# A change to a kernel

A Trainium2 kernel in raw Bass. Each change is traced through the code before it is run; then its result is given, and at the end why.

## The inputs

From the reference program:

~~~python
kernel_name = 'mk_seq_preln_d1_jaxref_r8_dc0886'
_drawn_inputs = setup_inputs
def setup_inputs(seed: int=0):
    np.random.seed(seed)
    _w = jnp.asarray
    def _L0_attn_setup():
        import jax, jax.numpy as jnp
        import numpy as np
        B, L, D = (2, 256, 128)
        H, HD = (16, 64)
        LD = 32
        key = jax.random.key(seed)
        ks = jax.random.split(key, 6)
        s = lambda fan_in: 1.0 / np.sqrt(fan_in)
        x_bld = jax.random.normal(ks[0], (B, L, D), dtype=jnp.float32)
        Wq = jax.random.normal(ks[1], (D, H, HD), dtype=jnp.float32) * s(D)
        Wkv_down = jax.random.normal(ks[2], (D, LD), dtype=jnp.float32) * s(D)
        Wk_up = jax.random.normal(ks[3], (LD, H, HD), dtype=jnp.float32) * s(LD)
        Wv_up = jax.random.normal(ks[4], (LD, H, HD), dtype=jnp.float32) * s(LD)
        Wout = jax.random.normal(ks[5], (H, HD, D), dtype=jnp.float32) * s(H * HD)
        return {'x_bld': x_bld, 'Wq': Wq, 'Wkv_down': Wkv_down, 'Wk_up': Wk_up, 'Wv_up': Wv_up, 'Wout': Wout}
    _L0_attn_in = _L0_attn_setup()
    def _L0_ffn_setup():
        import jax, jax.numpy as jnp
        import numpy as np
        TEMPERATURE = 0.5
        CAPACITY_FACTOR = 1.25
        TOP_K = 1
        key = jax.random.key(seed)
        ks = jax.random.split(key, 5)
        B, S, D, H, E = (4, 256, 128, 256, 8)
        s = 0.02
        return {'x': jax.random.normal(ks[0], (B, S, D), jnp.float32), 'gate_w': jax.random.normal(ks[1], (E, D), jnp.float32) * s, 'gate_b': jnp.zeros((E,), jnp.float32), 'rms_w': jnp.ones((E,), jnp.float32), 'w1': jax.random.normal(ks[2], (E, D, H), jnp.float32) * s, 'b1': jnp.zeros((E, H), jnp.float32), 'w2': jax.random.normal(ks[3], (E, H, D), jnp.float32) * s, 'b2': jnp.zeros((E, D), jnp.float32)}
    _L0_ffn_in = _L0_ffn_setup()
    _d = {'L0_attn_x_bld': _L0_attn_in['x_bld'], 'L0_attn_Wq': _L0_attn_in['Wq'], 'L0_attn_Wkv_down': _L0_attn_in['Wkv_down'], 'L0_attn_Wk_up': _L0_attn_in['Wk_up'], 'L0_attn_Wv_up': _L0_attn_in['Wv_up'], 'L0_attn_Wout': _L0_attn_in['Wout'], 'L0_ffn_gate_w': _L0_ffn_in['gate_w'], 'L0_ffn_gate_b': _L0_ffn_in['gate_b'], 'L0_ffn_rms_w': _L0_ffn_in['rms_w'], 'L0_ffn_w1': _L0_ffn_in['w1'], 'L0_ffn_b1': _L0_ffn_in['b1'], 'L0_ffn_w2': _L0_ffn_in['w2'], 'L0_ffn_b2': _L0_ffn_in['b2']}
    _x0 = _d['L0_attn_x_bld']
    _d['L0_attn_x_bld'] = jax.random.normal(jax.random.fold_in(jax.random.key(seed), 1), (32, 256, 128), dtype=_x0.dtype)
    del _x0
    return _d
def setup_inputs(seed=0):
    import zlib
    import numpy as np
    out = dict(_drawn_inputs(seed))
    spreads = {'L0_ffn_gate_b': (0.0, 0.1),
     'L0_ffn_rms_w': (1.0, 0.2),
     'L0_ffn_b1': (0.0, 0.1),
     'L0_ffn_b2': (0.0, 0.1)}
    factors = {}
    for name, (base, spread) in spreads.items():
        noise = np.random.default_rng([zlib.crc32(name.encode()), seed]).standard_normal(out[name].shape)
        drawn = base * np.exp(spread * noise) if base else spread * noise
        out[name] = jnp.asarray(drawn.astype(out[name].dtype))
    for name, factor in factors.items():
        out[name] = (out[name] * factor).astype(out[name].dtype)
    return out
~~~

## The kernel

This version passes the check below. Parts that the changes do not touch are left out, as marked.

~~~python
import concourse.bass as bass
from concourse import mybir
from contextlib import ExitStack
def preln_block(nc, x, Wq, Wkv, Wk_up, Wv_up, Wout, gate_w, gate_b, rms_w, w1, b1, w2, b2, out):
    F32, F32R, BF16 = mybir.dt.float32, mybir.dt.float32r, mybir.dt.bfloat16
    ALU, ACT, AX = mybir.AluOpType, mybir.ActivationFunctionType, mybir.AxisListType
    B, L, D = x.shape
    _, H, HD = Wq.shape
    C = Wkv.shape[1]
    E, _, FH = w1.shape
    P = 128
    G = P // C
    NG = H // G
    QT = L // P
    NT = B * QT
    NBUF = 3
    PR = 6
    HC = E * FH // P
# ... lines 19 to 25 left out
    KS = 3 * C
# ... lines 27 to 31 left out
    with keep:
        def sem(name):
            return keep.enter_context(nc.semaphore(name))
        def sb(name, shape, dt=F32):
            return keep.enter_context(nc.sbuf_tensor(name, shape, dt))
# ... lines 37 to 41 left out
        ident = sb("ident", [P, P])
        neg_ident = sb("neg_ident", [P, P], F32R)
        w1_raw = sb("w1_raw", [P, E, FH])
        w2_raw = sb("w2_raw", [P, HC, D])
        banks = [keep.enter_context(nc.psum_tensor(f"bank{i}", [P, 512], F32)) for i in range(2)]
        SA = keep.enter_context(nc.psum_tensor("scores_q", [P, 3, 512], F32))
        SB_ = keep.enter_context(nc.psum_tensor("scores_k", [P, 3, 512], F32))
        Qs = [sb(f"Qstack{i}", [P, H, L], F32R) for i in range(NBUF)]
        Ls = [sb(f"Lstack{i}", [P, L], F32R) for i in range(NBUF)]
        Ln = [sb(f"latent{i}", [P, QT, C], F32) for i in range(NBUF)]
        Pr = [sb(f"probs{i}", [P, PG + G * P], F32) for i in range(PR)]
        xn = sb("xn", [P, QT, D], F32)
        xnT = sb("xnT", [P, L], F32)
        xT_hi = sb("xT_hi", [P, L], F32R)
        xT_lo = sb("xT_lo", [P, L], F32R)
        q_hi = sb("q_hi", [P, NG, L], F32R)
        q_lo = sb("q_lo", [P, NG, L], F32R)
        qmax = sb("qmax", [P, H, QT], F32)
        m_hi = sb("m_hi", [H * QT, P], F32R)
        m_lo = sb("m_lo", [H * QT, P], F32R)
# ... lines 62 to 66 left out
        wk_sb = Pr[1][0:C, 0:H * HD]
        wv_sb = Pr[2][0:C, 0:H * HD]
        wo_sb = Pr[3][:, 0:H * HD].rearrange("p (g o) -> p g o", o=D)
        wqT = Pr[4][:, 0:H * HD].rearrange("p (g d) -> p g d", d=D)
# ... lines 71 to 77 stand in the diff
        mask = sb("mask", [P, L])
        one_t = sb("one_t", [P, NG, C], F32)
        neg_half = sb("neg_half", [P, SQ], F32)
        x_in = [sem(f"x_in{i}") for i in range(5)]
        wq_in, wk_in, wo_in, lat_in, ffn_in = sem("wq_in"), sem("wk_in"), sem("wo_in"), sem("lat_in"), sem("ffn_in")
        consts, zeroed = sem("consts"), sem("zeroed")
        ones_set, selects_begun = sem("ones_set"), sem("selects_begun")
        k_zeroed, wT_ready, wT_copied, v_copied = sem("k_zeroed"), sem("wT_ready"), sem("wT_copied"), sem("v_copied")
        A_ready, A_copied, vo_ready, vo_copied = sem("A_ready"), sem("A_copied"), sem("vo_ready"), sem("vo_copied")
        var_ready, rstd_done = sem("var_ready"), sem("rstd_done")
        maxima_begun = sem("maxima_begun")
        stats_done, aggr_done = sem("stats_done"), sem("aggr_done")
# ... lines 90 to 95 stand in the diff
        m_stacked = [sem(f"m_stacked{i}") for i in range(NBUF)]
        scores_ready, max_done = sem("scores_ready"), sem("max_done")
        mT_ready, mhi_done, m_done = sem("mT_ready"), sem("mhi_done"), sem("m_done")
        scoresT_ready, exp_done, masked, summed = sem("scoresT_ready"), sem("exp_done"), sem("masked"), sem("summed")
        o_ready, o_copied, d_ready, rden_done = sem("o_ready"), sem("o_copied"), sem("d_ready"), sem("rden_done")
        on_done, out_ready, x1_done, stats2_done = sem("on_done"), sem("out_ready"), sem("x1_done"), sem("stats2_done")
# ... lines 102 to 109 left out
        def columns(t, k):
            return t[:, 2 * k:2 * k + 2, :].rearrange("p a q -> p (a q)")
# ... lines 112 to 115 left out
        def later(b, k):
            return not isinstance(b, int) or b >= k
        def turn(r, u, k):
            return r + (u + k) // NBUF, (u + k) % NBUF
# ... lines 120 to 129 left out
        b1_rows = sb("b1_rows", [HC, P], F32)
        b1_col = sb("b1_col", [P, HC], F32)
        gw = sb("gw", [E, D], F32)
        gw_parts = sb("gw_parts", [P, 2, E], F32R)
        gate_rows = sb("gate_rows", [1, 2, E], F32)
        b2_rows = sb("b2_rows", [E, D], F32)
        ones = sb("ones", [E, P], F32)
        gate_bc = sb("gate_bc", [P, 2, E], F32)
        zero_col, gelu_of_zero = sb("zero_col", [P, 1]), sb("gelu_of_zero", [P, 1])
        b2_col = sb("b2_col", [D, 1], F32)
# ... lines 140 to 149 left out
        z = sb("z", [P, CT, E], F32)
        ez = sb("ez", [P, CT, E], F32)
        zmax = sb("zmax", [P, CT], F32)
# ... lines 153 to 159 stand in the diff
        b1_in, gw_in, b2_in = sem("b1_in"), sem("gw_in"), sem("b2_in")
        small_ready, gwh_done, small_done, w_hi_done, w_lo_done = [sem(n_) for n_ in
            ("small_ready", "gwh_done", "small_done", "w_hi_done", "w_lo_done")]
        st2 = sb("st2", [P, CT, 6], F32)
        st2_done, aggrs_begun = sem("st2_done"), sem("aggrs_begun")
        fv = sem("fv")
        var_done, rstd2_done, xn2_done, xT2_ready, xhi_done, xlo_done = [sem(n_) for n_ in
            ("var_done", "rstd2_done", "xn2_done", "xT2_ready", "xhi_done", "xlo_done")]
        lg_ready, ms_done, rms_done, z_done, ez_done, norm_done = [sem(n_) for n_ in
            ("lg_ready", "ms_done", "rms_done", "z_done", "ez_done", "norm_done")]
        up_ready, hhi_done, hid_done, hlo_done, down_done = [sem(n_) for n_ in
# ... lines 171 to 181 left out
        def after(c, k):
            return not isinstance(c, int) or c >= k
        with nc.Block() as block:
            @block.sync
            def _(sp):
                sp.dma_start(X[:, 0:FIRST, :], x_tiles[:, 0:FIRST, :]).then_inc(x_in[0], 16)
                sp.dma_start(wq_sb, Wq.rearrange("d h k -> d (h k)")).then_inc(wq_in, 16)
                sp.dma_start(wk_sb, Wk_up.rearrange("c h k -> c (h k)")).then_inc(wk_in, 16)
                sp.dma_start(wv_sb, Wv_up.rearrange("c h k -> c (h k)")).then_inc(wk_in, 16)
                sp.dma_start(X[:, FIRST:SQ, :], x_tiles[:, FIRST:SQ, :]).then_inc(x_in[1], 16)
                sp.dma_start(wo_sb, Wout.rearrange("(g a) k o -> (a k) g o", a=2)).then_inc(wo_in, 16)
                for n in range(1, 4):
                    sp.dma_start(X[:, SQ * n:SQ * n + SQ, :], x_tiles[:, SQ * n:SQ * n + SQ, :]).then_inc(x_in[n + 1], 16)
                sp.dma_start(w1_raw[:, :, :], w1.rearrange("e d f -> d e f")).then_inc(ffn_in, 16)
                sp.dma_start(w2_raw[:, :, :], w2.rearrange("e (a p) d -> p (e a) d", p=P)).then_inc(ffn_in, 16)
                sp.dma_start(gw[:, :], gate_w).then_inc(gw_in, 16)
                sp.dma_start(gate_rows[:, 0, :], gate_b.rearrange("(o e) -> o e", o=1)).then_inc(gw_in, 16)
                sp.dma_start(gate_rows[:, 1, :], rms_w.rearrange("(o e) -> o e", o=1)).then_inc(gw_in, 16)
# ... lines 200 to 221 stand in the diff
                    sp.wait_ge(y_done, c + 1)
                    sp.dma_start(out_tiles[:, bass.ds(c * CT, CT), :], y[u][:, :, :]).then_inc(stored[u], 16)
                chunks(sp, chunk_step)
                for u in range(2):
                    sp.wait_ge(stored[u], 16 * (NC // 2))
            @block.gpsimd
            def _(pool):
                pool.memset(ident[:, :], 0.0).then_inc(zeroed, 1)
# ... lines 230 to 249 left out
                def low_xT(b):
                    pool.wait_ge(xT_copied, b + 1)
                    pool.tensor_tensor(xT_lo[:, :], xnT[:, :], xT_hi[:, :].bitcast(F32), ALU.subtract).then_inc(xT_lo_done, 1)
# ... lines 253 to 256 left out
                def mask_probs(b, t, u):
                    pool.wait_ge(exp_done, NG * b + t + 1)
                    pool.sem_inc(selects_begun, 1)
                    blocks = Pr[(NG * u + t) % PR][:, :].rearrange("p (n q) -> p n q", q=P)
                    for part in (blocks[:, 0:2 * G:2, :], blocks[:, 2 * G:3 * G, :]):
                        ins = pool.affine_select(out=part, in_=part, compare_op=ALU.is_ge, fill=0.0, base=0,
                                                 pattern=[[0, G], [1, P]], channel_multiplier=-1)
                    ins.then_inc(masked, 1)
# ... lines 265 to 269 left out
                def divide(b):
# ... lines 271 to 274 left out
                    pool.tensor_tensor(On[:, :, :], O[:, :, :], rdb[:, :, :], ALU.mult).then_inc(on_done, 1)
# ... lines 276 to 278 left out
                def gates(c):
                    pool.wait_ge(ms_done, c + 1)
                    pool.tensor_tensor(rms[:, :], ms[:, :], neg_half[:, 0:CT], ALU.pow).then_inc(rms_done, 1)
                    pool.wait_ge(z_done, c + 1)
                    pool.tensor_tensor(ez[:, :, :].rearrange("p j e -> p (j e)"), euler[:, :],
                                       z[:, :, :].rearrange("p j e -> p (j e)"), ALU.pow).then_inc(ez_done, 1)
# ... lines 285 to 297 stand in the diff
                    mask_probs(i, 3, u)
                    if isinstance(i, int) and i in (1, 2):
                        root(SQ * (i + 1), SQ, 4 * i + 3)
                batches(pool, step)
                divide(B - 1)
# ... lines 303 to 309 left out
            def _(act):
# ... lines 311 to 315 left out
                for s in range(2):
                    half = slice(HD * s, HD * s + HD)
                    act.activation(wkT[half, :, s, :], SB_[half, 2, 0:H // 2 * C].rearrange("p (g c) -> p g c", c=C),
                                   ACT.Copy).then_inc(wT_copied, 1)
                act.activation(wvT, SB_[:, 2, H // 2 * C:H * C].rearrange("p (g c) -> p g c", c=C), ACT.Copy).then_inc(v_copied, 1)
                def copy_A():
                    act.wait_ge(A_ready, 1)
                    act.activation(A_hi[:, :, :].rearrange("p h c -> p (h c)"), SA[:, 0, :], ACT.Copy, scale=float(HD) ** -0.5)
                    act.activation(A_full, SA[:, 0, :], ACT.Copy, scale=float(HD) ** -0.5).then_inc(A_copied, 1)
                def copy_vo():
                    act.wait_ge(vo_ready, 1)
                    for s in range(2):
                        ins = act.activation(Wvo[:, s::2, :], SB_[:, s, 0:NG // 2 * D].rearrange("p (t o) -> p t o", o=D), ACT.Copy)
# ... lines 329 to 354 stand in the diff
                        act.wait_ge(on_done, b)
                    act.activation(O[:, t, :], banks[int(t != 1)][:, 0:L], ACT.Copy).then_inc(o_copied, 1)
                def exps(b, t, u):
                    act.wait_ge(scoresT_ready, NG * b + t + 1)
                    if t >= 2 and later(b, 1):
                        act.wait_ge(d_ready, b)
                    if t < 2 and later(b, 2):
                        act.wait_ge(d_ready, b - 1)
                    bank = score_banks(b, t)
# ... lines 364 to 405 stand in the diff
                        if more and k == 10:
                            high_x(c + 1, 1 - u)
                        act.wait_ge(up_ready, HC * c + k + 1)
                        if k >= NH or after(c, 1):
                            act.wait_ge(down_done, HC * c + k + 1 - NH)
                        act.activation(h_hi[k % NH][:, :], up_banks[k % RU], ACT.Gelu,
                                       bias=b1_col[:, k:k + 1]).then_inc(hhi_done, 1)
                        act.activation(hid[k % NH][:, :], up_banks[k % RU], ACT.Gelu,
                                       bias=b1_col[:, k:k + 1]).then_inc(hid_done, 1)
                chunks(act, chunk_step)
            @block.vector
            def _(dve):
                dve.memset(wkT, 0.0).then_inc(k_zeroed, 1)
# ... lines 419 to 424 stand in the diff
                        ins = dve.bn_stats(stats[:, k, :], X[:, k, :])
                    ins.then_inc(stats_done, 1)
# ... lines 427 to 431 left out
                    dve.tensor_scalar(std[:, first:first + n], mv[:, first:first + n, 1], EPS, None,
                                      ALU.add).then_inc(var_ready, 1)
                def normalize(b):
                    if later(b, 1):
                        dve.wait_ge(xT_ready, b)
                    for s in range(QT):
                        n = bass.ds(b * QT + s, 1)
                        ins = dve.tensor_scalar(xn[:, s, :], X[:, n, :].rearrange("p o d -> p (o d)"),
# ... lines 440 to 454 stand in the diff
                            if a_ == 0:
                                part, late = bank[:, 0, j * P:j * P + P], mask[:, P:L]
                            else:
                                part, late = bank[:, a_, j % 2 * L:j % 2 * L + L], mask[:, :]
                            ins = dve.tensor_tensor_reduce(part, part, late, 1.0, MASKED, ALU.add, ALU.max,
                                                           qmax[:, G * t + j, min(a_, 1):min(a_, 1) + 1])
                        ins.then_inc(max_done, 1)
                def split_max(b, r, u):
                    dve.wait_ge(mT_ready, b + 1)
                    if later(b, 1):
                        rr, uu = turn(r, u, -1)
                        dve.wait_ge(m_stacked[uu], 32 * (rr + 1))
# ... lines 467 to 544 left out
                def finish(c, r, u):
# ... lines 546 to 549 left out
                    for k in range(CT):
                        n = bass.ds(c * CT + k, 1)
                        ins = dve.scalar_tensor_tensor(y[u][:, k, :], bank_y[:, k * D:k * D + D], norm[u][:, k:k + 1],
                                                       X[:, n, :].rearrange("p o d -> p (o d)"), ALU.mult, ALU.add)
                    ins.then_inc(y_done, 1)
                def low_weights(k):
                    dve.wait_ge(w_hi_done, k + 1)
                    raw, high, low = ((w1_raw, w1_hi, w1_lo), (w2_raw, w2_hi, w2_lo))[k]
# ... lines 558 to 588 stand in the diff
                normalize(2)
                dve.wait_ge(consts, 3)
                for t in range(NG):
                    maxima(0, t)
# ... lines 593 to 597 left out
                def step(i, r, u, ahead):
# ... lines 599 to 607 left out
                    if not ahead:
                        low_x(0, 0)
                        dve.wait_ge(small_done, 1)
# ... lines 611 to 621 stand in the diff
                        normalize_chunk(0, 0)
                    if ahead:
                        maxima(i + 1, 3)
                        split_max(i + 1, *turn(r, u, 1))
# ... lines 626 to 666 left out
            def _(pe):
# ... lines 668 to 683 left out
                def weights_vo():
                    pe.wait_ge(wo_in, 16)
                    pe.wait_ge(v_copied, 1)
                    for h in range(H):
                        g, s, t, j = h // 2, h % 2, h % G, h // G
                        rows = slice(HD * s, HD * s + HD)
                        ins = pe.matmul(SB_[C * j:C * j + C, s, t // 2 * D:t // 2 * D + D], wvT[rows, g, :], wo_sb[rows, g, :],
                                        start=True, stop=True)
                    ins.then_inc(vo_ready, 1)
# ... lines 693 to 721 stand in the diff
                    before = 2 if isinstance(b, int) and b == 0 else 1
                    for a_ in some:
                        if t >= before or later(b, 1):
                            pe.wait_ge(max_done, 3 * (NG * b + t - before) + a_ + 1)
                        if t == 0 and a_ == 0 and later(b, 1):
                            pe.wait_ge(m_done, b)
                        for j in range(G) if a_ == 0 else range(2 * a_ - 2, 2 * a_):
                            h = G * t + j
                            if a_ == 0:
                                ins = pe.matmul(bank[:, 0, j * P:j * P + P], Qs[u][0:KS, h, 0:P], Ls[u][0:KS, 0:P],
                                                start=True, stop=True)
                            else:
                                ins = pe.matmul(bank[:, a_, j % 2 * L:j % 2 * L + L], Qs[u][0:KS, h, P:L], Ls[u][0:KS, :],
                                                start=True, stop=True)
                        ins.then_inc(scores_ready, 1)
                def scores_T(b, t, u):
                    K = KS + 2
                    bank = score_banks(b, t)
                    for a_ in range(2):
                        h = G * t + 2 * a_
                        pe.matmul(bank[:, a_, :], Ls[u][0:K, 0:P], Qs[u][0:K, h:h + 2, :].rearrange("p h q -> p (h q)"),
                                  start=True, stop=True)
                    pe.matmul(bank[:, 2, :], Ls[u][0:K, P:L], Qs[u][0:K, G * t:G * t + G, P:L],
                              start=True, stop=True).then_inc(scoresT_ready, 1)
# ... lines 746 to 751 left out
                def weigh(b, t, u, bank):
                    pe.wait_ge(masked, NG * b + t + 1)
                    for s, j, p, q in parts(u, t):
                        ins = pe.matmul(bank[C * j:C * j + C, q], Ln[u][:, s, :], p, start=(s == 0), stop=(s == 1),
                                        skip_group_check=True)
                    ins.then_inc(o_ready, 1)
                def sums(b, u, bank):
                    for t in range(NG):
# ... lines 760 to 766 left out
                        else:
                            pe.wait_ge(masked, NG * b + t + 1)
                            for s, j, p, q in parts(u, t):
                                ins = pe.matmul(bank[C * j:C * j + C, q], one_t[:, t, :], p, start=False, stop=(s == 1),
                                                skip_group_check=True)
# ... lines 772 to 791 left out
                def logits(c, u):
                    pe.wait_ge(xlo_done, c + 1)
                    for k in range(CT):
# ... lines 795 to 798 left out
                        ins = pe.matmul(bank_x(c)[:, at:at + E], x_lo[u][:, tok], gw_parts[:, 0, :], start=False, stop=True,
                                        skip_group_check=True)
# ... lines 801 to 815 left out
                def turn_y(c):
# ... lines 817 to 819 left out
                    for j in range(CT):
                        ins = pe.transpose(bank_y[:, j * D:j * D + D], yT[:, j * P:j * P + P], ident[:, :])
                    ins.then_inc(yT_turned, 1)
                def turn_small():
# ... lines 824 to 837 stand in the diff
                pe.wait_ge(lat_lo_done, 1)
                queries(0, 1)
                pe.wait_ge(neg_ready, 1)
                queries_rest(0, 0)
                queries_rest(0, 1)
# ... lines 843 to 850 stand in the diff
                queries_rest(1, 0)
                queries_rest(1, 1)
# ... lines 853 to 935 stand in the diff
                batches(pe, step)
                pe.wait_ge(exp_done, NG * B)
                def chunk_step(c, r, u, more):
                    if not after(c, 1):
# ... lines 940 to 984 left out
~~~

## The check

Each version is built for the chip and then run in the instruction-level simulator with its race detector on. The run must end, and the outputs must be finite and agree with the reference within bounds. A version can fail by a data race, a semaphore race, a deadlock, NaN or inf, wrong values, a read of memory that it has not written, or a refusal by the build. The simulator fills memory that was never written with NaN and refuses most reads of bytes that still belong to an earlier tile.

## Change 1, to the kernel above

~~~diff
--- before.py
+++ after.py
@@ -71,7 +71,8 @@
         wkT = Pr[5][:, 0:H * C].rearrange("p (g s c) -> p g s c", s=2, c=C)
         wvT = Pr[5][:, H * C:H * C + H // 2 * C].rearrange("p (g c) -> p g c", c=C)
         wlat = sb("wlat", [P, C], F32)
-        wlat_hi, wlat_lo = sb("wlat_hi", [P, 3, C], F32R), sb("wlat_lo", [P, 3, C], F32R)
+        wlat_hi, wlat_lo = sb("wlat_hi", [P, KS], F32R), sb("wlat_lo", [P, KS], F32R)
+        less_high, both = sb("less_high", [P, KS], F32R), sb("both", [P, C], F32R)
         A_hi, A_lo = sb("A_hi", [P, H, C], F32R), sb("A_lo", [P, H, C], F32R)
         A_full = O[:, 0:H * C // L, :].rearrange("p t q -> p (t q)")
         Wvo = sb("Wvo", [P, NG, D], F32)
@@ -90,6 +91,7 @@
         xn_ready, xT_ready, xT_copied, xT_lo_done = sem("xn_ready"), sem("xT_ready"), sem("xT_copied"), sem("xT_lo_done")
         wlat_hi_done, wlat_done, A_lo_done = sem("wlat_hi_done"), sem("wlat_done"), sem("A_lo_done")
         lat_ready, lat_hi_done, lat_lo_done = sem("lat_ready"), sem("lat_hi_done"), sem("lat_lo_done")
+        lat_rest, select_zeroed, select_ready = sem("lat_rest"), sem("select_zeroed"), sem("select_ready")
         q_ready, q_hi_done, q_rest, q_lo_done = sem("q_ready"), sem("q_hi_done"), sem("q_rest"), sem("q_lo_done")
         neg_ready, rdb_in = sem("neg_ready"), sem("rdb_in")
         q_stacked = [[sem(f"q_stacked{i}_{t}") for t in range(NG)] for i in range(NBUF)]
@@ -153,7 +155,7 @@
         g = sb("g", [P, CT], F32)
         norm = [sb(f"norm{u}", [P, CT], F32) for u in range(2)]
         def bank_x(c):
-            return SB_[:, 0, :] if after(c, 1) else banks[0][:, :]
+            return SB_[:, 0, :] if after(c, 1) else banks[1][:, :]
         bank_y = SB_[:, 1, :]
         up_banks = [SB_[:, 2, :], SA[:, 0, :], SA[:, 1, :], SA[:, 2, :]]
         sum_banks = [banks[1], banks[0]]
@@ -200,22 +202,34 @@
                 sp.dma_start(b2_rows[:, :], b2).then_inc(b2_in, 16)
                 sp.dma_start(b1_rows[:, :], b1.rearrange("e (a p) -> (e a) p", p=P)).then_inc(b1_in, 16)
                 def stack_q(b, r, u):
-                    for k, src, done in ((0, q_hi, q_hi_done), (2, q_hi, q_hi_done), (1, q_lo, q_lo_done)):
-                        sp.wait_ge(done, 2 * b + 2)
-                        for t in range(NG):
-                            sp.dma_start(Qs[u][k * C:(k + 1) * C, G * t:G * t + G, :].bitcast(F32),
-                                         src[t * C:(t + 1) * C, :, :].bitcast(F32)).then_inc(q_stacked[u][t], 16)
+                    sp.wait_ge(q_hi_done, 2 * b + 2)
+                    for t in range(NG):
+                        sp.dma_start(Qs[u][0:2 * C, G * t:G * t + G, :].rearrange("p h q -> p (h q)").bitcast(F32),
+                                     q_hi[t * C:(t + 1) * C, :, :].rearrange("c j q -> c (j q)").bitcast(F32).unsqueeze(1).to_broadcast(
+                                         [C, 2, G * L])).then_inc(q_stacked[u][t], 16)
+                    sp.wait_ge(q_lo_done, 2 * b + 2)
+                    for t in range(NG):
+                        sp.dma_start(Qs[u][2 * C:KS, G * t:G * t + G, :].bitcast(F32),
+                                     q_lo[t * C:(t + 1) * C, :, :].bitcast(F32)).then_inc(q_stacked[u][t], 16)
+                def stack_m(b, r, u):
+                    sp.wait_ge(m_done, b + 1)
+                    for k, src in enumerate((m_hi, m_lo)):
+                        sp.dma_start(Qs[u][KS + k:KS + k + 1, :, :].rearrange("o h (s q) -> o (h s) q", q=P).bitcast(F32),
+                                     src[:, :].bitcast(F32)).then_inc(m_stacked[u], 16)
                 def spread_sums(b):
                     sp.wait_ge(rden_done, b + 1)
                     for t in range(NG):
                         sp.dma_start(rdb[:, t, :], rden[t::NG, :].unsqueeze(1).to_broadcast([P // NG, NG, L])).then_inc(rdb_in, 16)
                 stack_q(0, 0, 0)
                 stack_q(1, 0, 1)
+                stack_m(0, 0, 0)
                 def step(i, r, u, ahead):
                     if later(i, 1):
                         spread_sums(i - 1)
                     if ahead >= 2:
                         stack_q(i + 2, *turn(r, u, 2))
+                    if ahead:
+                        stack_m(i + 1, *turn(r, u, 1))
                 batches(sp, step)
                 spread_sums(B - 1)
                 def chunk_step(c, r, u, more):
@@ -285,13 +299,13 @@
                 def step(i, r, u, ahead):
                     if ahead == 1:
                         rsqrt_var(0, 0)
+                    if ahead >= 2:
+                        low_xT(i + 2)
                     mask_probs(i, 0, u)
-                    if ahead >= 2:
-                        low_xT(i + 2)
                     sum_probs(i, 0, u)
-                    mask_probs(i, 1, u)
                     if later(i, 1):
                         divide(i - 1)
+                    mask_probs(i, 1, u)
                     mask_probs(i, 2, u)
                     sum_probs(i, 1, u)
                     sum_probs(i, 2, u)
@@ -329,26 +343,29 @@
                     ins.then_inc(vo_copied, 1)
                 def copy_xT(b):
                     act.wait_ge(xT_ready, b + 1)
-                    act.activation(xT_hi[:, :], banks[0][:, 0:L], ACT.Copy)
-                    act.activation(xnT[:, :], banks[0][:, 0:L], ACT.Copy).then_inc(xT_copied, 1)
+                    act.activation(xT_hi[:, :], banks[1][:, 0:L], ACT.Copy)
+                    act.activation(xnT[:, :], banks[1][:, 0:L], ACT.Copy).then_inc(xT_copied, 1)
+                def copy_tokens(u):
+                    return act.activation(Ln[u][:, :, :].rearrange("p s c -> p (s c)"), banks[1][:, L:L + QT * C], ACT.Copy)
                 def high_latents(b, u):
                     act.wait_ge(lat_ready, b + 1)
-                    act.activation(Ls[u][0:KS, :], banks[0][0:KS, 0:L], ACT.Copy)
-                    act.activation(Ln[u][:, :, :].rearrange("p s c -> p (s c)"), banks[0][:, L:L + QT * C],
-                                   ACT.Copy).then_inc(lat_hi_done, 1)
-                def high_queries(b, before):
+                    ins = act.activation(Ls[u][0:KS, :], banks[1][0:KS, 0:L], ACT.Copy)
+                    if later(b, 1):
+                        ins = copy_tokens((u + NBUF - 1) % NBUF)
+                    ins.then_inc(lat_hi_done, 1)
+                def low_latents(b, u):
+                    act.wait_ge(lat_rest, b + 1)
+                    act.activation(Ls[u][0:2 * C, :], banks[1][0:2 * C, 0:L], ACT.Copy).then_inc(lat_lo_done, 1)
+                def stacks_gone(before):
                     if before is not None:
                         for t in range(NG):
-                            act.wait_ge(q_stacked[before[1]][t], 16 * 3 * (before[0] + 1))
-                    for dst, ready, done in ((q_hi, q_ready, q_hi_done), (q_lo, q_rest, q_lo_done)):
-                        for k in range(2):
-                            act.wait_ge(ready, 2 * b + k + 1)
-                            act.activation(columns(dst, k), banks[1 - k][:, :], ACT.Copy).then_inc(done, 1)
-                def stack_m(b, r, u):
-                    act.wait_ge(m_done, b + 1)
-                    for k, src in enumerate((m_hi, m_lo)):
-                        act.dma_start(Qs[u][KS + k:KS + k + 1, :, :].rearrange("o h (s q) -> o (h s) q", q=P).bitcast(F32),
-                                     src[:, :].bitcast(F32)).then_inc(m_stacked[u], 16)
+                            act.wait_ge(q_stacked[before[1]][t], 16 * 2 * (before[0] + 1))
+                def high_half(b, k):
+                    act.wait_ge(q_ready, 2 * b + k + 1)
+                    act.activation(columns(q_hi, k), banks[k][:, :], ACT.Copy).then_inc(q_hi_done, 1)
+                def low_half(b, k):
+                    act.wait_ge(q_rest, 2 * b + k + 1)
+                    act.activation(columns(q_lo, k), banks[k][:, :], ACT.Copy).then_inc(q_lo_done, 1)
                 def copy_o(b, t):
                     act.wait_ge(o_ready, NG * b + t + 1)
                     if later(b, 1):
@@ -364,42 +381,54 @@
                     act.activation(Pr[(NG * u + t) % PR][:, 0:PG], bank[:, :, :].rearrange("p a q -> p (a q)"), ACT.Exp).then_inc(exp_done, 1)
                 copy_xT(0)
                 high_latents(0, 0)
+                low_latents(0, 0)
                 copy_A()
-                high_queries(0, None)
+                high_half(0, 0)
+                high_half(0, 1)
+                low_half(0, 0)
+                low_half(0, 1)
                 copy_vo()
                 copy_xT(1)
                 high_latents(1, 1)
-                high_queries(1, (0, 0))
+                low_latents(1, 1)
+                stacks_gone((0, 0))
+                high_half(1, 0)
+                high_half(1, 1)
+                low_half(1, 0)
+                low_half(1, 1)
                 def high_x(c, u):
                     act.wait_ge(xT2_ready, c + 1)
                     act.activation(x_hi[u], bank_x(c), ACT.Copy).then_inc(xhi_done, 1)
-                stack_m(0, 0, 0)
                 def step(i, r, u, ahead):
+                    if ahead >= 2:
+                        copy_xT(i + 2)
                     exps(i, 0, u)
                     if ahead >= 2:
-                        copy_xT(i + 2)
-                    if ahead == 1:
+                        high_latents(i + 2, (u + 2) % NBUF)
+                        low_latents(i + 2, (u + 2) % NBUF)
+                        stacks_gone(turn(r, u, 1))
+                        high_half(i + 2, 0)
+                    elif ahead:
+                        act.wait_ge(lat_ready, B + 1)
+                        copy_tokens((u + 1) % NBUF).then_inc(lat_hi_done, 1)
                         act.wait_ge(ffn_in, 32)
                         act.activation(w1_hi, w1_raw[:, :, :], ACT.Copy).then_inc(w_hi_done, 1)
-                    if not ahead:
+                    else:
                         high_x(0, 0)
                     exps(i, 1, u)
-                    if ahead == 1:
+                    if ahead >= 2:
+                        high_half(i + 2, 1)
+                        low_half(i + 2, 0)
+                        low_half(i + 2, 1)
+                    elif ahead:
                         act.activation(w2_hi, w2_raw[:, :, :], ACT.Copy).then_inc(w_hi_done, 1)
                         act.wait_ge(small_done, 1)
-                    if ahead >= 2:
-                        high_latents(i + 2, (u + 2) % NBUF)
-                        high_queries(i + 2, turn(r, u, 1))
                     exps(i, 2, u)
-                    copy_o(i, 0)
-                    copy_o(i, 1)
                     exps(i, 3, u)
                     if not ahead:
                         act.activation(gelu_of_zero[:, :], zero_col[:, :], ACT.Gelu)
-                    if ahead:
-                        stack_m(i + 1, *turn(r, u, 1))
-                    copy_o(i, 2)
-                    copy_o(i, 3)
+                    for t in range(NG):
+                        copy_o(i, t)
                 batches(act, step)
                 def chunk_step(c, r, u, more):
                     for k in range(HC):
@@ -419,6 +448,7 @@
                 for u in range(NBUF):
                     ins = dve.memset(Ls[u][KS:P, :].bitcast(F32), -1.0)
                 ins.then_inc(ones_set, 1)
+                dve.memset(less_high[:, :].bitcast(F32), 0.0).then_inc(select_zeroed, 1)
                 def token_stats(piece, load, first, n):
                     dve.wait_ge(x_in[load], 16)
                     for k in range(first, first + n):
@@ -440,15 +470,11 @@
                                                 mv[:, n, 0:1].rearrange("p o d -> p (o d)"), rstd[:, n],
                                                 ALU.subtract, ALU.mult)
                     ins.then_inc(xn_ready, 1)
-                def low_latents(b, u):
-                    dve.wait_ge(lat_hi_done, b + 1)
-                    dve.tensor_tensor(Ls[u][2 * C:KS, :], banks[0][2 * C:KS, 0:L], Ls[u][2 * C:KS, :].bitcast(F32),
-                                      ALU.subtract).then_inc(lat_lo_done, 1)
-                def maxima(b, t, some=(0, 1, 2)):
+                def maxima(b, t):
                     bank = query_banks(b, t)
                     if t == 0 and later(b, 1):
                         dve.wait_ge(mT_ready, b)
-                    for a_ in some:
+                    for a_ in range(3):
                         dve.wait_ge(scores_ready, 3 * (NG * b + t) + a_ + 1)
                         dve.sem_inc(maxima_begun, 1)
                         for j in range(G) if a_ == 0 else range(2 * a_ - 2, 2 * a_):
@@ -558,31 +584,37 @@
                     dve.tensor_tensor(low, raw[:, :, :], high.bitcast(F32), ALU.subtract).then_inc(w_lo_done, 1)
                 def small_weights():
                     dve.wait_ge(small_ready, 1)
-                    dve.tensor_copy(gw_parts[:, 0, :], banks[0][:, HC:HC + E]).then_inc(gwh_done, 1)
+                    dve.tensor_copy(gw_parts[:, 0, :], banks[1][:, HC:HC + E]).then_inc(gwh_done, 1)
                     dve.wait_ge(gwh_done, 1)
-                    dve.tensor_tensor(gw_parts[:, 1, :], banks[0][:, HC:HC + E], gw_parts[:, 0, :].bitcast(F32), ALU.subtract)
-                    dve.tensor_copy(gate_bc[:, 0, :], banks[0][:, HC + E:HC + 2 * E])
-                    dve.tensor_scalar(gate_bc[:, 1, :], banks[0][:, HC + 2 * E:HC + 3 * E], 2.0, None, ALU.mult)
-                    dve.tensor_copy(b1_col[:, :], banks[0][:, 0:HC])
-                    dve.tensor_copy(b2_col[:, :], banks[0][:, D:D + 1]).then_inc(small_done, 1)
+                    dve.tensor_tensor(gw_parts[:, 1, :], banks[1][:, HC:HC + E], gw_parts[:, 0, :].bitcast(F32), ALU.subtract)
+                    dve.tensor_copy(gate_bc[:, 0, :], banks[1][:, HC + E:HC + 2 * E])
+                    dve.tensor_scalar(gate_bc[:, 1, :], banks[1][:, HC + 2 * E:HC + 3 * E], 2.0, None, ALU.mult)
+                    dve.tensor_copy(b1_col[:, :], banks[1][:, 0:HC])
+                    dve.tensor_copy(b2_col[:, :], banks[1][:, D:D + 1]).then_inc(small_done, 1)
                 dve.wait_ge(lat_in, 16)
-                thrice = wlat[:, :].unsqueeze(1).to_broadcast([P, 3, C])
-                dve.tensor_copy(wlat_hi[:, :, :], thrice).then_inc(wlat_hi_done, 1)
-                dve.wait_ge(wlat_hi_done, 1)
-                dve.tensor_tensor(wlat_lo[:, :, :], thrice, wlat_hi[:, :, :].bitcast(F32), ALU.subtract).then_inc(wlat_done, 1)
+                def twice(w):
+                    return w[:, 0:2 * C].rearrange("p (c r) -> p c r", r=2)
+                wlat2 = wlat[:, :].unsqueeze(2).to_broadcast([P, C, 2])
+                dve.tensor_copy(twice(wlat_hi), wlat2).then_inc(wlat_hi_done, 1)
+                dve.tensor_copy(wlat_hi[:, 2 * C:KS], wlat[:, :]).then_inc(wlat_hi_done, 1)
+                dve.wait_ge(wlat_hi_done, 2)
+                dve.tensor_tensor(twice(wlat_lo), wlat2, twice(wlat_hi).bitcast(F32), ALU.subtract).then_inc(wlat_done, 1)
+                dve.tensor_tensor(wlat_lo[:, 2 * C:KS], wlat[:, :], wlat_hi[:, 2 * C:KS].bitcast(F32),
+                                  ALU.subtract).then_inc(wlat_done, 1)
                 token_stats(0, 0, 0, FIRST)
                 dve.wait_ge(consts, 1)
                 dve.tensor_scalar(neg_ident[:, :], ident[:, :], -1.0, None, ALU.mult).then_inc(neg_ready, 1)
+                dve.wait_ge(select_zeroed, 1)
+                dve.tensor_scalar(twice(less_high)[:, :, 1], ident[:, 0:2 * C:2], -1.0, None, ALU.mult).then_inc(select_ready, 1)
+                dve.tensor_tensor(both[:, :], ident[:, 0:2 * C:2], ident[:, 1:2 * C:2], ALU.add).then_inc(select_ready, 1)
                 dve.wait_ge(rstd_done, 1)
                 normalize(0)
                 normalize(1)
-                low_latents(0, 0)
                 token_stats(1, 1, FIRST, SQ - FIRST)
                 dve.wait_ge(A_copied, 1)
                 dve.tensor_tensor(A_lo[:, :, :].rearrange("p h c -> p (h c)"), A_full,
                                   A_hi[:, :, :].rearrange("p h c -> p (h c)").bitcast(F32), ALU.subtract).then_inc(A_lo_done, 1)
                 token_stats(2, 2, SQ, SQ // 2)
-                low_latents(1, 1)
                 token_stats(3, 2, SQ + SQ // 2, SQ // 2)
                 token_stats(4, 3, 2 * SQ, SQ // 2)
                 dve.wait_ge(rstd_done, 2)
@@ -611,11 +643,7 @@
                         gate_in(0)
                         low_weights(0)
                     if ahead:
-                        maxima(i + 1, 2, (0,))
-                    if ahead >= 2:
-                        low_latents(i + 2, (u + 2) % NBUF)
-                    if ahead:
-                        maxima(i + 1, 2, (1, 2))
+                        maxima(i + 1, 2)
                     if ahead == 2:
                         chunk_stats(0, 0)
                     if ahead == 1:
@@ -693,29 +721,33 @@
                 def transpose_x(b):
                     pe.wait_ge(xn_ready, b + 1)
                     for s in range(QT):
-                        ins = pe.transpose(banks[0][:, s * P:s * P + P], xn[:, s, :], ident[:, :])
+                        ins = pe.transpose(banks[1][:, s * P:s * P + P], xn[:, s, :], ident[:, :])
                     ins.then_inc(xT_ready, 1)
-                def latents_by_token(b):
-                    pe.wait_ge(xT_copied, b + 1)
+                def latents_by_token(u):
                     for s in range(QT):
-                        pe.matmul(banks[0][:, L + s * C:L + s * C + C], xnT[:, s * P:s * P + P], wlat[:, :],
-                                  start=True, stop=True)
+                        ins = pe.matmul(banks[1][:, L + s * C:L + s * C + C], Ls[u][0:2 * C, s * P:s * P + P], both[0:2 * C, :],
+                                        start=True, stop=True)
+                    return ins
                 def latents(b):
                     pe.wait_ge(xT_lo_done, b + 1)
                     for m, (w, xs) in enumerate(((wlat_hi, xT_hi), (wlat_lo, xT_hi), (wlat_hi, xT_lo))):
-                        ins = pe.matmul(banks[0][0:KS, 0:L], w[:, :, :].rearrange("p k c -> p (k c)"), xs[:, :],
-                                        start=(m == 0), stop=(m == 2))
+                        ins = pe.matmul(banks[1][0:KS, 0:L], w[:, :], xs[:, :], start=(m == 0), stop=(m == 2),
+                                        skip_group_check=True)
                     ins.then_inc(lat_ready, 1)
+                def latents_rest(b, u):
+                    pe.wait_ge(lat_hi_done, b + 1)
+                    pe.matmul(banks[1][0:KS, 0:L], less_high[0:KS, :], Ls[u][0:KS, :], start=False, stop=True,
+                              skip_group_check=True).then_inc(lat_rest, 1)
                 def queries(b, k):
                     for t in range(2 * k, 2 * k + 2):
                         for m, (w, xs) in enumerate(((A_hi, xT_hi), (A_lo, xT_hi), (A_hi, xT_lo))):
-                            ins = pe.matmul(banks[1 - k][:, t % 2 * L:t % 2 * L + L],
+                            ins = pe.matmul(banks[k][:, t % 2 * L:t % 2 * L + L],
                                             w[:, G * t:G * t + G, :].rearrange("p h c -> p (h c)"), xs[:, :],
                                             start=(m == 0 and t % 2 == 0), stop=(m == 2), skip_group_check=True)
                     ins.then_inc(q_ready, 1)
                 def queries_rest(b, k):
                     pe.wait_ge(q_hi_done, 2 * b + k + 1)
-                    pe.matmul(banks[1 - k][:, :], neg_ident[:, :], columns(q_hi, k), start=False, stop=True,
+                    pe.matmul(banks[k][:, :], neg_ident[:, :], columns(q_hi, k), start=False, stop=True,
                               skip_group_check=True).then_inc(q_rest, 1)
                 def scores(b, t, u, some=(0, 1, 2)):
                     bank = query_banks(b, t)
@@ -824,14 +856,15 @@
                     pe.wait_ge(gw_in, 48)
                     pe.wait_ge(b2_in, 16)
                     pe.wait_ge(b1_in, 16)
-                    pe.transpose(banks[0][:, 0:HC], b1_rows[:, :], ident[0:HC, 0:HC])
-                    pe.transpose(banks[0][:, HC:HC + E], gw[:, :], ident[0:E, 0:E])
-                    pe.matmul(banks[0][:, HC + E:HC + 3 * E], ones[0:1, :], gate_rows[:, :, :].rearrange("o a e -> o (a e)"), start=True, stop=True)
-                    pe.matmul(banks[0][:, D:D + 1], b2_rows[:, :], ones[:, 0:1], start=True, stop=True).then_inc(small_ready, 1)
+                    pe.transpose(banks[1][:, 0:HC], b1_rows[:, :], ident[0:HC, 0:HC])
+                    pe.transpose(banks[1][:, HC:HC + E], gw[:, :], ident[0:E, 0:E])
+                    pe.matmul(banks[1][:, HC + E:HC + 3 * E], ones[0:1, :], gate_rows[:, :, :].rearrange("o a e -> o (a e)"), start=True, stop=True)
+                    pe.matmul(banks[1][:, D:D + 1], b2_rows[:, :], ones[:, 0:1], start=True, stop=True).then_inc(small_ready, 1)
                 transpose_x(0)
-                pe.wait_ge(wlat_done, 1)
-                latents_by_token(0)
+                pe.wait_ge(wlat_done, 2)
                 latents(0)
+                pe.wait_ge(select_ready, 2)
+                latents_rest(0, 0)
                 weights_A()
                 pe.wait_ge(A_lo_done, 1)
                 queries(0, 0)
@@ -843,8 +876,10 @@
                 weights_vo()
                 pe.wait_ge(q_lo_done, 2)
                 transpose_x(1)
-                latents_by_token(1)
+                pe.wait_ge(xT_copied, 2)
+                latents_by_token(0)
                 latents(1)
+                latents_rest(1, 1)
                 queries(1, 0)
                 pe.wait_ge(lat_lo_done, 2)
                 queries(1, 1)
@@ -853,83 +888,94 @@
                 pe.wait_ge(ones_set, 1)
                 pe.wait_ge(vo_copied, 1)
                 for t in range(NG):
-                    pe.wait_ge(q_stacked[0][t], 16 * 3)
+                    pe.wait_ge(q_stacked[0][t], 16 * 2)
                     scores(0, t, 0)
                 transpose_max(0)
                 pe.wait_ge(q_lo_done, 4)
-                pe.wait_ge(q_stacked[1][0], 16 * 3)
+                pe.wait_ge(q_stacked[1][0], 16 * 2)
                 scores(1, 0, 1)
-                def scores_of(b, t, r, u, some=(0, 1, 2)):
-                    pe.wait_ge(q_stacked[u][t], 16 * 3 * (r + 1))
-                    scores(b, t, u, some)
                 def step(i, r, u, ahead):
                     r1, u1 = turn(r, u, 1)
-                    pe.wait_ge(m_stacked[u], 32 * (r + 1))
+                    r2, u2 = turn(r, u, 2)
+                    if ahead:
+                        pe.wait_ge(q_stacked[u1][1], 16 * 2 * (r1 + 1))
+                        scores(i + 1, 1, u1, (0, 1))
                     if later(i, 1):
-                        pe.wait_ge(exp_done, NG * i - (0 if ahead else 1))
-                    scores_T(i, 0, u)
-                    if ahead:
-                        scores_of(i + 1, 1, r1, u1)
-                    if later(i, 1):
-                        pe.wait_ge(rden_done, i)
+                        pe.wait_ge(o_copied, NG * i)
                     if ahead >= 2:
                         transpose_x(i + 2)
                     elif ahead:
                         turn_small()
+                        latents_by_token(u1).then_inc(lat_ready, 1)
                     else:
                         transpose_chunk(0)
+                    pe.wait_ge(m_stacked[u], 32 * (r + 1))
+                    if later(i, 1):
+                        pe.wait_ge(exp_done, NG * i)
+                    scores_T(i, 0, u)
+                    if ahead:
+                        scores(i + 1, 1, u1, (2,))
+                    if ahead >= 2:
+                        pe.wait_ge(xT_copied, i + 3)
+                        latents_by_token(u1)
+                        if later(i, 1):
+                            pe.wait_ge(rden_done, i)
+                        pe.wait_ge(xT_lo_done, i + 3)
+                        queries(i + 2, 0)
+                        latents(i + 2)
                     pe.wait_ge(exp_done, NG * i + (1 if ahead else 0))
                     scores_T(i, 1, u)
-                    if ahead >= 2:
-                        latents_by_token(i + 2)
-                        scores_of(i + 1, 2, r1, u1, (0,))
-                        latents(i + 2)
+                    if ahead:
+                        pe.wait_ge(q_stacked[u1][2], 16 * 2 * (r1 + 1))
+                        scores(i + 1, 2, u1, (0,))
+                    if ahead >= 2:
+                        latents_rest(i + 2, u2)
+                    if ahead:
                         scores(i + 1, 2, u1, (1,))
-                        if later(i, 1):
-                            pe.wait_ge(o_copied, NG * i)
-                        queries(i + 2, 0)
-                        scores(i + 1, 2, u1, (2,))
+                    if ahead >= 2:
                         pe.wait_ge(lat_lo_done, i + 3)
                         queries(i + 2, 1)
-                        scores_of(i + 1, 3, r1, u1, (0,))
+                    if ahead:
+                        scores(i + 1, 2, u1, (2,))
+                    if ahead >= 2:
                         queries_rest(i + 2, 0)
-                        queries_rest(i + 2, 1)
-                    elif ahead:
-                        scores_of(i + 1, 2, r1, u1)
-                        scores_of(i + 1, 3, r1, u1, (0,))
-                    else:
+                    if ahead:
+                        pe.wait_ge(q_stacked[u1][3], 16 * 2 * (r1 + 1))
+                        scores(i + 1, 3, u1, (0,))
+                    if not ahead:
                         pe.wait_ge(small_done, 1)
                         logits(0, 0)
                     pe.wait_ge(exp_done, NG * i + (2 if ahead else 1))
                     scores_T(i, 2, u)
+                    if ahead >= 2:
+                        queries_rest(i + 2, 1)
                     if ahead:
                         scores(i + 1, 3, u1, (1, 2))
-                    if ahead >= 2:
-                        pe.wait_ge(q_lo_done, 2 * i + 5)
-                    else:
-                        pe.wait_ge(o_copied, NG * i)
-                    weigh(i, 0, u, banks[1])
-                    if ahead >= 2:
-                        pe.wait_ge(q_lo_done, 2 * i + 6)
-                    elif ahead:
-                        pe.wait_ge(small_done, 1)
-                    else:
-                        pe.wait_ge(ms_done, 1)
-                    weigh(i, 1, u, banks[0])
                     pe.wait_ge(exp_done, NG * i + (3 if ahead else 2))
                     scores_T(i, 3, u)
-                    pe.wait_ge(o_copied, NG * i + 2)
+                    if ahead >= 2:
+                        pe.wait_ge(q_lo_done, 2 * i + 6)
                     if later(i, 1):
                         project(i - 1, banks[0], (0,))
                     if ahead:
                         transpose_max(i + 1)
                     if later(i, 1):
                         project(i - 1, banks[0], (1,))
-                    if ahead >= 2:
-                        scores_of(i + 2, 0, *turn(r, u, 2))
-                    weigh(i, 2, u, banks[1])
+                    if ahead == 1:
+                        pe.wait_ge(small_done, 1)
+                        pe.wait_ge(lat_hi_done, B + 1)
+                    elif not ahead:
+                        pe.wait_ge(ms_done, 1)
+                    weigh(i, 0, u, banks[1])
                     if later(i, 1):
                         pe.wait_ge(x1_done, i)
+                    weigh(i, 1, u, banks[0])
+                    pe.wait_ge(o_copied, NG * i + 1)
+                    weigh(i, 2, u, banks[1])
+                    if ahead >= 2:
+                        pe.wait_ge(q_stacked[u2][0], 16 * 2 * (r2 + 1))
+                        scores(i + 2, 0, u2)
+                    pe.wait_ge(o_copied, NG * i + 2)
                     sums(i, u, banks[0])
                     pe.wait_ge(o_copied, NG * i + 3)
                     weigh(i, 3, u, banks[1])
~~~

### Trace

1. Hunks in order.
- wlat_hi and wlat_lo become [P, KS]. `less_high` and `both` are new, as are lat_rest, select_zeroed and select_ready.
- bank_x(0) moves to banks[1].
- stack_q uses 2 DMAs per t, and stack_m moves from ACT to SP.
- Pool puts low_xT first and divide before mask 1.
- ACT: xT and latents use banks[1], query halves use banks[k], low_latents arrives, and all copy_o calls go last.
- DVE: `less_high` and `both` are built, low_latents goes, and maxima(i+1,2) is whole.
- PE: latents_rest arrives, latents_by_token reads Ls, and step is reordered.

2. Layout of the split. P=128, C=32, KS=96, G=4, NG=4, L=256. `twice(w)` puts latent c in columns 2c and 2c+1; columns 64..95 hold it once more. high_latents writes the rounded values in Ls rows 0..95. `less_high[:, 2c+1] = -ident[:, 2c]`, so latents_rest adds minus row 2c onto output row 2c+1 and zero elsewhere. low_latents then copies rows 0..63: row 2c is high and row 2c+1 is low. Rows 64..95 stay high.

3. Do the query rows match? `q_hi[...].unsqueeze(1).to_broadcast([C, 2, G * L])` into `Qs[u][0:2 * C]` gives row 2c+r = q_hi[c]; rows 64..95 get q_lo. The product is q_hi·(hi+lo) + q_lo·hi, which is right. The source repeats through a zero step and the destination names each byte once, which the Trainium skill's DMA page permits. `both[k,c]` is 1 at k=2c and 2c+1, so latents_by_token yields hi+lo per token. It matches.

4. Written before read? `less_high` is zeroed, then DVE waits select_zeroed 1, and PE waits select_ready 2, which also covers `both`. wlat_hi_done 2 precedes the subtraction and wlat_done 2 precedes latents(0). The memset through a bitcast to F32 matches the Ls memset in form. Growth is 384+128 bytes per partition.

5. Accumulation bits. As the Trainium skill's PSUM page says, a start clears the bank's bits for the quadrants written. In a middle step transpose_x(i+2) and then latents_by_token(u1) start banks[1]. latents(i+2) then starts rows 0..95, and latents_rest adds with start=False. Between them PE touches banks[0] (queries 0), SA and SB_ only. The bits survive.

6. Ln slots. high_latents(2, 2) calls copy_tokens(1), which is batch 1's slot; high_latents(1,1) fills slot 0. At ahead==1 copy_tokens((u+1)%3) fills the last batch, with lat_ready reaching B+1 and lat_hi_done reaching B+1, and PE waits for the latter. Ls[u1] was finished under lat_lo_done i+2 in the step before, and lat_lo_done 1 covers slot 0 in the prologue. All have a writer before the reader.

7. banks[1] through a middle step: o_copied NG*i, transpose_x, xT_copied i+3, by_token, latents, lat_hi_done i+3, rest, lat_lo_done i+3, queries 1, q_hi_done 2i+6, rest, q_lo_done 2i+6, weigh 0. Each hand-over has a wait. banks[0] at ahead≥2: rden_done i, queries 0, q_lo_done 2i+6, project, x1_done i, weigh 1, o_copied NG*i+2, sums.

8. In PE's step rden_done is now waited only under ahead>=2. Can project overwrite the sums at ahead 1 or 0? project must read On. On comes from divide, after the rdb DMA, and SP issues that DMA after `rden_done, b + 1`. project's own waits are left out, but its input leads back to the same event.

9. Counts. Two DMAs of 16 per t give 32 per use of a slot. PE waits 16*2*(r+1), and stacks_gone(turn(r,u,1)) waits the same for batch i+1 before q_hi is overwritten. stack_m(i+1) follows m_done i+2, ordered after older reads of that Qs slot by transpose_max.

10. Deadlock walk, middle step. PE: transpose_x, scores_T 0, queries 0, latents, scores_T 1, rest, queries 1, queries_rest 0, scores_T 2, queries_rest 1, scores_T 3. ACT: copy_xT, exp 0, high and low latents, high 0, exp 1, high 1, low 0, low 1, exp 2, exp 3, copies. lat_rest comes after exp_done NG*i+1, already given. q_rest 2i+6 comes after exp_done NG*i+2, also given before high 1. SP reaches stack_m after q_lo_done 2i+6, which does not need m. No cycle in these lines.

11. PE now waits `x1_done, i` before scores(i+2, 0); earlier the scores came first. If DVE took maxima(i+2, 0) before its x1 work, this would close a cycle. The order in DVE's step is in left-out lines, so no fault is established.

12. Last-but-one step: turn_small writes banks[1] columns up to 128, then latents_by_token(u1) writes columns 256..319 with no small_done wait. DVE's small_weights reads the same bank, and ACT's copy_tokens reads it after lat_ready. Bytes do not overlap, yet the skill's PSUM page calls any two engines on one bank and quadrant a collision. PE against DVE would be ordered if small_weights stands behind a maxima whose scores PE issued later, such as (i+1,1) part 2; that call site is left out. ACT against DVE would be two reads with no printed order. Timing separates them only loosely. The possible bank conflict stays open.

13. PE's score order still increments a_=0,1,2 for each t, so the 3*(NG*b+t)+a_+1 thresholds keep their meaning. At ahead==0, scores_T(i,0) waits exp_done NG*i, stricter than before. `ms_done` guards banks[1] after logits(0), since bank_x(0) moved there too.

14. Weighing: the arithmetic, slots and counts agree throughout. The riskiest new access is the by-token product beside the small weights in banks[1]; `pe.wait_ge(small_done, 1)` and `lat_hi_done, B + 1` close its overwrite by weigh, but the shared bank reads remain a possible fault. A hang through x1_done ranks below it. The forecast is a pass, with a data race as the main alternative.

Verdict before the run: it passes the check (chance of passing: 66 in 100).

### Result

The version failed with a data race.

~~~text
PsumBankConflict: PSUM bank conflict (core 0): DVE READ(bank1) and the earlier Activation READ(bank1) both use PSUM bank 1, partitions 0-31, and nothing orders them: the earlier instruction is Activation instruction #538 and engine DVE is only synchronized with Activation instructions through #536.
Prior Instruction I-1298 : ACT Activation wait:S[lat_ready]>=33 out=[dt.float32@latent1_set:[[64, 128], [1, 64]]] in=[dt.float32@bank1_set+256:[[512, 128], [1, 64]], 0, 1, 0] func=ActivationFunctionType.Copy  update:S[lat_hi_done]++1
Current Instruction I-3055 : DVE TensorCopy wait:S[small_ready]>=1 out=[dt.float32r@gw_parts_set:[[16, 128], [1, 8]]] in=[dt.float32@bank1_set+16:[[512, 128], [1, 8]]]  update:S[gwh_done]++1
~~~

## Trying a fix

Step 12 found this pair: the Activation is `copy_tokens` behind `lat_ready` 33 (B + 1), and the DVE TensorCopy is the first read in `small_weights`, behind `small_ready` alone. DVE must also wait for the token copy, and `lat_hi_done` at `B + 1` supplies that order.

~~~diff
--- before.py
+++ after.py
@@ -585,4 +585,5 @@
                 def small_weights():
                     dve.wait_ge(small_ready, 1)
+                    dve.wait_ge(lat_hi_done, B + 1)
                     dve.tensor_copy(gw_parts[:, 0, :], banks[1][:, HC:HC + E]).then_inc(gwh_done, 1)
                     dve.wait_ge(gwh_done, 1)
~~~

The wait puts every bank 1 read of `small_weights` after the ACT read, and through `lat_ready` after PE's token matmuls. ACT reaches its copy after `exps(i, 0, u)`, whose `scores_T` PE issues without `small_done`, so no printed cycle arises. A left-out call site could still matter, as could a second fault in the last step, which had the moved `bank_x(0)` and `ms_done`. A pass is more likely than either. Chance of passing: 81 in 100.

The patched version passed the check.

The run confirms that the added wait removes the reported conflict and brings no hang; no chip ran it. It orders DVE's first `banks[1]` read after ACT's `copy_tokens`, and so after PE's token matmuls. It gives up the freedom to run `small_weights` beside that copy. Another place, untried, is a `small_done` wait on PE before `latents_by_token(u1)`. Whether that can work depends on the left-out call of `small_weights`: if it stands behind a maxima whose scores PE issues only later, such as (i+1, 1) part 2, that wait would close a cycle and hang. The new `bank_x(0)` and `ms_done` passed, though only together with the rest.

## Why change 1 failed

The deciding rule is the check's own, and the Trainium skill's PSUM page gives the same one: engines must be ordered by bank and quadrant, reads against reads included.

The passing kernel kept `small_weights` on `banks[0]` and had no token copy in that step. There, ACT's next copy from `banks[0]` followed `weigh(i, 1, ...)`, behind `small_done`.

The skill measured ScalarE and VectorE reads overlapping in one bank and quadrant as an error with wrong data, so overlap there would do harm.

The trace in hindsight. Step 12 found exactly the reported pair: "ACT against DVE would be two reads with no printed order". It then added "Timing separates them only loosely", which orders nothing, and step 14 still forecast a pass. The two PE waits cited there, `small_done, 1` and `lat_hi_done, B + 1`, protect only the later `weigh`. They do not order DVE's read against ACT's.

Step 12's second pair, PE's token matmul against DVE's read, was tested only against a supposed placement behind a maxima. No message reports it, and the patched version orders it through the same wait. Step 7 walked `banks[1]` only through a middle step, so the last-but-one step's hand-over was missing there. Step 11's possible hang is not borne out: the patched version keeps that PE order and passed.

To carry over. When a change moves scratch work to another PSUM bank and adds a reader there, list every engine that touches that bank in each branch of the step. Require an order, by a wait or a chain of waits, between any two accesses by different engines that share a quadrant of the bank, even for two reads of different columns.
